# A change to a kernel

A Trainium2 kernel in Tile for eight cores. Each change is traced through the code before it is run; then its result is given, and at the end why.

## The inputs

From the reference program:

~~~python
kernel_name = 'mk_sandwich_d1_jaxref_r8_c62636'
~~~

The reference program's inputs, by name, type and shape, before any split over the cores:

~~~text
L0_attn_x: bfloat16 [16, 512, 128]
L0_attn_W_q: bfloat16 [128, 128]
L0_attn_b_q: bfloat16 [128]
L0_attn_W_k: bfloat16 [128, 128]
L0_attn_b_k: bfloat16 [128]
L0_attn_W_v: bfloat16 [128, 128]
L0_attn_b_v: bfloat16 [128]
L0_attn_W_o: bfloat16 [128, 128]
L0_attn_b_o: bfloat16 [128]
L0_attn_rel_k_table: bfloat16 [5, 8]
L0_attn_rel_v_table: bfloat16 [5, 8]
L0_ffn_router_w: bfloat16 [8, 128]
L0_ffn_router_bias: bfloat16 [8]
L0_ffn_sw1: bfloat16 [128, 256]
L0_ffn_sw3: bfloat16 [128, 256]
L0_ffn_sw2: bfloat16 [256, 128]
L0_ffn_ew1: bfloat16 [8, 128, 128]
L0_ffn_ew2: bfloat16 [8, 128, 128]
~~~

## The kernel

This version passes the check below.

~~~python
import concourse.bass as bass
from concourse import mybir
FP32 = mybir.dt.float32
BF = mybir.dt.bfloat16
AF = mybir.ActivationFunctionType
ALU = mybir.AluOpType
AX = mybir.AxisListType
H = 16
NE = 8
SCALE = 8.0 ** -0.5
EPS = 1e-5
LIMIT = 70.0
def input_shard_spec():
    return {"L0_attn_x": (("core_a", "core_b", "hbm"), None, None)}
def kernel(tc, ins, outs):
    nc = tc.nc
    out = outs[0]
    g = {k.replace("L0_attn_", "").replace("L0_ffn_", ""): v for k, v in ins.items()}
    from contextlib import ExitStack
    with ExitStack() as st:
        cpool = st.enter_context(tc.sbuf_pool(name="const", bufs=1))
        wk = st.enter_context(tc.sbuf_pool(name="work", bufs=3))
        ppool = st.enter_context(tc.sbuf_pool(name="probs", bufs=12))
        big = st.enter_context(tc.psum_pool(name="big", bufs=4))
        accp = st.enter_context(tc.psum_pool(name="accp", bufs=1))
        misc = st.enter_context(tc.psum_pool(name="misc", bufs=1))
        dpool = st.enter_context(tc.tile_pool(name="dram", bufs=1, space=bass.MemoryType.DRAM))
        def C(shape, dt, name):
            return cpool.tile(shape, dt, name=name)
        xt = C([128, 2, 512], BF, "xt")
        xall = C([128, 8, 1024], BF, "xall")
        okf = C([128, 8], BF, "okf")
        okall = C([128, 8, 8], BF, "okall")
        xv = g["x"][:, :, :].rearrange("b (t p) d -> p b t d", p=128)
        w = {n: C([128, 128], BF, n) for n in ("W_q", "W_k", "W_v", "W_o")}
        rowb = C([3, 128], BF, "rowb")
        rowr = C([NE, 128], BF, "rowr")
        tabs = C([10, 8], BF, "tabs")
        bv_rep = C([128, 128], BF, "bv_rep")
        rv0_rep = C([128, 8], BF, "rv0_rep")
        def load_x(lo, n):
            t = lo % 4
            nc.sync.dma_start(out=xt[:, lo // 4, 128 * t:128 * (t + n)].rearrange("p (t d) -> p t d", d=128),
                              in_=xv[:, lo // 4, t:t + n, :])
        def xtile(b, t):
            return xt[:, b, 128 * t:128 * t + 128]
        load_x(0, 2)
        nc.scalar.dma_start(out=tabs[0:5, :], in_=g["rel_k_table"][:, :])
        nc.sync.dma_start(out=rowb[1:2, :], in_=g["b_k"][:].unsqueeze(0))
        nc.scalar.dma_start(out=w["W_k"][:], in_=g["W_k"][:, :])
        nc.sync.dma_start(out=rowb[0:1, :], in_=g["b_q"][:].unsqueeze(0))
        nc.scalar.dma_start(out=tabs[5:10, :], in_=g["rel_v_table"][:, :])
        nc.sync.dma_start(out=rowb[2:3, :], in_=g["b_v"][:].unsqueeze(0))
        nc.scalar.dma_start(out=w["W_q"][:], in_=g["W_q"][:, :])
        load_x(2, 2)
        nc.scalar.dma_start(out=w["W_v"][:], in_=g["W_v"][:, :])
        nc.sync.dma_start(out=bv_rep[:], in_=g["b_v"][:].partition_broadcast(128))
        nc.scalar.dma_start(out=rv0_rep[:], in_=g["rel_v_table"][0, :].partition_broadcast(128))
        load_x(4, 4)
        nc.sync.dma_start(out=rowr[:], in_=g["router_w"][:, :])
        ident = C([128, 128], BF, "ident")
        nc.gpsimd.memset(ident[:], 0.0)
        nc.gpsimd.affine_select(out=ident[:], in_=ident[:], pattern=[[-1, 128]], compare_op=ALU.not_equal,
                                fill=1.0, base=0, channel_multiplier=1)
        neghalf = C([128, 8], FP32, "neghalf")
        nc.gpsimd.memset(neghalf[:], -0.5)
        hm = C([128, H], FP32, "hm")
        nc.gpsimd.memset(hm[:], 1.0)
        nc.gpsimd.affine_select(out=hm[:], in_=hm[:], pattern=[[-8, H]], compare_op=ALU.is_ge,
                                fill=0.0, base=0, channel_multiplier=1)
        nc.gpsimd.affine_select(out=hm[:], in_=hm[:], pattern=[[8, H]], compare_op=ALU.is_ge,
                                fill=0.0, base=7, channel_multiplier=-1)
        vaug = C([128, 8, H, 9], BF, "vaug")
        mneg = C([128, 128], BF, "mneg")
        dmy = C([128, 1], FP32, "dmy")
        tabx = C([10, H, 8], BF, "tabx")
        cols = C([128, 32], FP32, "cols")
        kb3 = C([128, 3], FP32, "kb3")
        def bias_columns():
            ps_c = misc.tile([128, 32], FP32, name="ps_c", tag="p0")
            nc.tensor.matmul(ps_c[:, 16:26], lhsT=tabx[:].rearrange("p h d -> p (h d)"),
                             rhs=ident[0:10, 0:10], start=True, stop=True)
            nc.tensor.matmul(ps_c[:, 8:11], lhsT=rowb[:], rhs=ident[0:3, 0:3], start=True, stop=True)
            nc.vector.tensor_copy(out=cols[:, 16:26], in_=ps_c[:, 16:26])
            nc.vector.tensor_copy(out=cols[:, 8:11], in_=ps_c[:, 8:11])
            nc.vector.tensor_scalar(out=kb3[:], in0=cols[:, 16:19], scalar1=cols[:, 9:10], scalar2=None, op0=ALU.add)
        def router_columns():
            ps_r = misc.tile([128, NE], FP32, name="ps_r", tag="p0")
            nc.tensor.matmul(ps_r[:], lhsT=rowr[:], rhs=ident[0:NE, 0:NE], start=True, stop=True)
            nc.vector.tensor_copy(out=cols[:, 0:8], in_=ps_r[:])
        rwT, vb3, kd = cols[:, 0:8], C([128, 3], FP32, "vb3"), C([128, 3], FP32, "kd")
        vb = C([128, H, 8], FP32, "vb")
        def late_constants():
            nc.gpsimd.tensor_tensor(out=vb[:], in0=bv_rep[:].rearrange("p (h d) -> p h d", d=8),
                                    in1=rv0_rep[:].unsqueeze(1).to_broadcast([128, H, 8]), op=ALU.add)
        sw1 = C([128, 256], BF, "sw1")
        sw3 = C([128, 256], BF, "sw3")
        sw2 = C([128, 2, 128], BF, "sw2")
        ew1 = C([128, NE, 128], BF, "ew1")
        ew2 = C([128, NE, 128], BF, "ew2")
        xt2 = C([128, 3, 2, 128], BF, "xt2")
        bo_rep = C([128, 128], BF, "bo_rep")
        rb_rep = C([128, NE], BF, "rb_rep")
        bones = C([128, H, 8], BF, "bones")
        pnum = C([128, H, 9], BF, "pnum")
        pden = C([128, H, 9], BF, "pden")
        identf = C([128, 128], FP32, "identf")
        sel = C([128, NE, 128], BF, "sel")
        ones = C([128, 128], BF, "ones")
        combs = C([128, 5, 2, 128], BF, "combs")
        comb = [combs[:, i, :, :] for i in range(5)]
        bos = C([128, 128], BF, "bos")
        sw2h = C([128, 2, 128], BF, "sw2h")
        rb2 = C([128, NE], FP32, "rb2")
        def early_constants():
            nc.gpsimd.memset(mneg[:], 0.0)
            nc.gpsimd.affine_select(out=mneg[:], in_=mneg[:], pattern=[[1, 128]], compare_op=ALU.is_ge, fill=-30000.0,
                                    base=-2, channel_multiplier=-1)
            nc.gpsimd.memset(ones[:], 1.0)
            nc.gpsimd.tensor_copy(out=identf[:], in_=ident[:])
            nc.gpsimd.tensor_copy(out=bones[:], in_=hm[:].unsqueeze(2).to_broadcast([128, H, 8]))
            nc.gpsimd.memset(pnum[:], 0.0)
            nc.gpsimd.affine_select(out=pnum[:, :, 0:8], in_=pnum[:, :, 0:8], pattern=[[-8, H], [-1, 8]],
                                    compare_op=ALU.not_equal, fill=1.0, base=0, channel_multiplier=1)
            nc.gpsimd.memset(pden[:], 0.0)
            nc.gpsimd.tensor_scalar(out=pden[:, :, 8], in0=hm[:], scalar1=0.125, scalar2=0.0, op0=ALU.mult, op1=ALU.add)
        def sel_constant():
            for e in range(NE):
                nc.gpsimd.tensor_copy(out=sel[:, e, :], in_=ident[:, e:e + 1].to_broadcast([128, 128]))
        def later_constants():
            nc.sync.dma_start(out=w["W_o"][:], in_=g["W_o"][:, :])
            nc.sync.dma_start(out=bo_rep[:], in_=g["b_o"][:].partition_broadcast(128))
            xp = g["x"][:, :, :].rearrange("b (u p i) d -> b u p i d", u=2, p=128, i=2)
            for j in range(3):
                nc.sync.dma_start(out=xt2[:, j, :, :], in_=xp[j // 2, j % 2])
            nc.sync.dma_start(out=rb_rep[:], in_=g["router_bias"][:].partition_broadcast(128))
            nc.sync.dma_start(out=sw1[:], in_=g["sw1"][:, :])
            nc.sync.dma_start(out=sw3[:], in_=g["sw3"][:, :])
            nc.sync.dma_start(out=sw2[:], in_=g["sw2"][:, :].rearrange("(c p) d -> p c d", p=128))
            nc.sync.dma_start(out=ew1[:], in_=g["ew1"][:, :, :].rearrange("e p h -> p e h"))
            nc.sync.dma_start(out=ew2[:], in_=g["ew2"][:, :, :].rearrange("e p h -> p e h"))
        def rel_columns():
            nc.vector.tensor_scalar(out=vb3[:], in0=cols[:, 21:24], scalar1=cols[:, 10:11], scalar2=None, op0=ALU.add)
            nc.vector.tensor_scalar(out=kd[:], in0=cols[:, 16:19], scalar1=cols[:, 16:17], scalar2=None,
                                    op0=ALU.subtract)
        def last_constants():
            nc.gpsimd.tensor_scalar(out=bos[:], in0=bo_rep[:], scalar1=1.0 / 128, scalar2=0.0, op0=ALU.mult, op1=ALU.add)
            nc.gpsimd.tensor_scalar(out=rb2[:], in0=rb_rep[:], scalar1=2.0, scalar2=0.0, op0=ALU.mult, op1=ALU.add)
            nc.gpsimd.tensor_scalar(out=sw2h[:], in0=sw2[:], scalar1=0.5, scalar2=0.0, op0=ALU.mult, op1=ALU.add)
        def rstd_of(mv, n, name):
            r = wk.tile([128, n], FP32, name=name + "_r")
            nc.vector.tensor_scalar(out=mv[:, :, 1], in0=mv[:, :, 1], scalar1=EPS, scalar2=None, op0=ALU.add)
            nc.gpsimd.tensor_tensor(out=r[:], in0=mv[:, :, 1], in1=neghalf[:, 0:n], op=ALU.pow)
            return r
        def ln_stats(srcs, name):
            n = len(srcs)
            stt = wk.tile([128, n, 6], FP32, name=name + "_st")
            mv = wk.tile([128, n, 2], FP32, name=name + "_mv")
            for i, s in enumerate(srcs):
                nc.vector.bn_stats(out=stt[:, i, :], in_=s)
            for i in range(n):
                nc.vector.bn_aggr(out=mv[:, i, :], in_=stt[:, i, :])
            return mv, rstd_of(mv, n, name)
        xnT = C([128, 2, 512], BF, "xnT")
        QT = C([128, 2, 512], BF, "QT")
        K0 = C([128, 2, 512], BF, "K0")
        kpad = [C([128, H, 512], BF, f"kpad{b}") for b in range(2)]
        numT = C([128, 2, 512], BF, "numT")
        denT = C([128, 2, 512], BF, "denT")
        def head(b, t0, nt):
            n, lo = 128 * nt, 128 * t0
            mv, r = ln_stats([xtile(b, t0 + i) for i in range(nt)], "ln1")
            yield
            xn = wk.tile([128, nt, 128], BF, name="xn")
            for i in range(nt):
                nc.vector.tensor_scalar(out=xn[:, i, :], in0=xtile(b, t0 + i), scalar1=mv[:, i, 0:1],
                                        scalar2=r[:, i:i + 1], op0=ALU.subtract, op1=ALU.mult)
            if b == 0 and t0 == 0:
                nc.vector.tensor_copy(out=tabx[:], in_=tabs[:].unsqueeze(1).to_broadcast([10, H, 8]))
            pt = misc.tile([128, nt, 128], BF, name="pt", tag="m")
            for i in range(nt):
                nc.tensor.transpose(pt[:, i, :], xn[:, i, :], ident[:])
            nc.vector.tensor_copy(out=xnT[:, b, lo:lo + n], in_=pt[:].rearrange("p a c -> p (a c)"))
            yield
            pk = misc.tile([128, n], FP32, name="pk", tag="p0")
            nc.tensor.matmul(pk[:], lhsT=w["W_k"][:], rhs=xnT[:, b, lo:lo + n], start=True, stop=True)
            pq = misc.tile([128, n], FP32, name="pq", tag="p1")
            nc.tensor.matmul(pq[:], lhsT=w["W_q"][:], rhs=xnT[:, b, lo:lo + n], start=True, stop=True)
            if t0 == 0 and b == 0:
                nc.scalar.activation(out=K0[:, b, lo:lo + n], in_=pk[:], func=AF.Identity, bias=kb3[:, 0:1])
            else:
                nc.vector.tensor_scalar(out=K0[:, b, lo:lo + n], in0=pk[:], scalar1=kb3[:, 0:1],
                                        scalar2=None, op0=ALU.add)
            nc.vector.tensor_scalar(out=QT[:, b, lo:lo + n], in0=pq[:], scalar1=cols[:, 8:9],
                                    scalar2=None, op0=ALU.add)
            yield
            pv = misc.tile([128, n], FP32, name="pv", tag="m")
            for i in range(nt):
                nc.tensor.matmul(pv[:, 128 * i:128 * i + 128], lhsT=xnT[:, b, lo + 128 * i:lo + 128 * i + 128],
                                 rhs=w["W_v"][:], start=True, stop=True)
            def values():
                nc.vector.tensor_tensor(out=vaug[:, 4 * b + t0:4 * b + t0 + nt, :, 0:8],
                                        in0=pv[:].rearrange("p (t h d) -> p t h d", t=nt, d=8),
                                        in1=vb[:].unsqueeze(1).to_broadcast([128, nt, H, 8]), op=ALU.add)
            if b == 1:
                values()
            for h in range(H):
                if b == 0:
                    nc.vector.tensor_scalar(out=kpad[b][:, h, lo:lo + n], in0=K0[:, b, lo:lo + n],
                                            scalar1=hm[:, h:h + 1], scalar2=None, op0=ALU.mult)
                else:
                    nc.sync.dma_start(out=kpad[b][8 * h:8 * h + 8, h, lo:lo + n],
                                      in_=K0[8 * h:8 * h + 8, b, lo:lo + n])
                if h == 7 and b == 0:
                    values()
                    yield
        def diag(b, lo, n):
            l1 = max(lo, 1)
            z = l1 - lo
            T = wk.tile([128, 2, n], BF, name="T")
            if z:
                nc.gpsimd.memset(T[:, 1, 0:1], 0.0)
            e = nc.vector
            e.scalar_tensor_tensor(out=T[:, 0, :], in0=K0[:, b, lo:lo + n], scalar=kd[:, 2:3],
                                   in1=QT[:, b, lo:lo + n], op0=ALU.add, op1=ALU.mult)
            e.scalar_tensor_tensor(out=T[:, 1, z:n], in0=K0[:, b, l1 - 1:lo + n - 1], scalar=kd[:, 1:2],
                                   in1=QT[:, b, l1:lo + n], op0=ALU.add, op1=ALU.mult)
            pc = misc.tile([128, 2, n], FP32, name="pc", tag="m")
            for j in range(2):
                nc.tensor.matmul(pc[:, j, :], lhsT=bones[:].rearrange("p h d -> p (h d)"), rhs=T[:, j, :],
                                 start=True, stop=True)
            yield
            E = wk.tile([128, 2, n], BF, name="E")
            nc.scalar.activation(out=E[:], in_=pc[:], func=AF.Exp, scale=SCALE)
            if z:
                nc.gpsimd.memset(E[:, 1, 0:1], 0.0)
            pv = misc.tile([128, 2, n], FP32, name="pvd", tag="m")
            nc.tensor.matmul(pv[:, 0, :], lhsT=w["W_v"][:], rhs=xnT[:, b, lo:lo + n], start=True, stop=True)
            nc.tensor.matmul(pv[:, 1, z:n], lhsT=w["W_v"][:], rhs=xnT[:, b, l1 - 1:lo + n - 1], start=True, stop=True)
            t1 = wk.tile([128, n], BF, name="t1")
            if z:
                nc.gpsimd.memset(t1[:, 0:1], 0.0)
            nc.vector.scalar_tensor_tensor(out=t1[:, z:n], in0=pv[:, 1, z:n], scalar=vb3[:, 1:2], in1=E[:, 1, z:n],
                                           op0=ALU.add, op1=ALU.mult)
            nu = numT[:, b, lo:lo + n]
            nc.vector.scalar_tensor_tensor(out=nu, in0=pv[:, 0, :], scalar=vb3[:, 2:3], in1=E[:, 0, :],
                                           op0=ALU.add, op1=ALU.mult)
            nc.vector.tensor_tensor(out=nu, in0=nu, in1=t1[:], op=ALU.add)
            nc.vector.tensor_tensor(out=denT[:, b, lo:lo + n], in0=E[:, 0, :], in1=E[:, 1, :], op=ALU.add)
        units = [(0, 0, 2), (0, 256, 2), (1, 0, 2), (1, 256, 1), (1, 384, 1)]
        def attn_steps(b, q0, nt):
            t0 = q0 // 128
            steps = []
            for gp in range(2):
                h8 = range(8 * gp, 8 * gp + 8)
                if nt == 1:
                    steps += [[(h, kb, q0, 128) for h in h8] for kb in range(t0, -1, -1)]
                    continue
                wide = [[(4 * hg + i, kb, q0, 256) for i in range(4)] for hg in (2 * gp, 2 * gp + 1)
                        for kb in range(t0 + 1)]
                tri = [[(h, t0 + 1, q0 + 128, 128) for h in h8]]
                steps += wide + tri
            if nt == 1:
                steps = [s for kb in range(t0 + 1) for s in (steps[kb], steps[t0 + 1 + kb])]
            steps = [s[i * len(s) // 2:(i + 1) * len(s) // 2] for s in steps for i in range(2)]
            if nt == 1 or t0 == 0:
                return steps
            mixed = []
            for gp in range(2):
                mine = [s for s in steps if s[0][0] // 8 == gp]
                plain = [s for s in mine if s[0][1] < t0]
                diags = [s for s in mine if s[0][1] >= t0]
                first = 2 if gp == 0 and b == 0 else 0
                mixed += plain[:first]
                plain = plain[first:]
                while diags or plain:
                    mixed += diags[:1] + plain[:1]
                    diags, plain = diags[1:], plain[1:]
            return mixed
        last_mask = [None]
        def scores(b, step):
            wd = step[0][3]
            S = big.tile([128, 512], FP32, name="S", tag="S")
            rel = step[0][2] - 128 * step[0][1]
            per = 512 // wd
            tri = rel == 0 and wd == 128
            if tri:
                nc.tensor.matmul(S[:], lhsT=ident[:], rhs=mneg[:].unsqueeze(1).to_broadcast([128, 4, 128]), start=True,
                                 stop=False, skip_group_check=True)
            for i, (h, kb, q0, _) in enumerate(step):
                nc.tensor.matmul(S[:, i * wd:(i + 1) * wd], lhsT=kpad[b][:, h, 128 * kb:128 * kb + 128],
                                 rhs=QT[:, b, q0:q0 + wd], start=not tri, stop=True, skip_group_check=True)
            P = ppool.tile([128, 512], BF, name="P")
            ex = nc.scalar.activation(out=P[:], in_=S[:], func=AF.Exp, scale=SCALE)
            if rel <= 128 and not tri:
                cut = min(wd, 129) if rel == 0 else 1
                Pb = P[:].rearrange("p (n w) -> p n w", w=wd)[:, :, 0:cut]
                last_mask[0] = nc.gpsimd.affine_select(out=Pb, in_=Pb, pattern=[[0, per], [1, cut]], compare_op=ALU.is_ge,
                                                       fill=0.0, base=rel - 2, channel_multiplier=-1)
            return P, ex
        def weigh(b, u0, step, P, acc, first):
            wd = step[0][3]
            for i, (h, kb, q0, _) in enumerate(step):
                for o in range(0, wd, 128):
                    nc.tensor.matmul(acc[:, (q0 + o - u0) // 128, h, :], lhsT=P[:, i * wd + o:i * wd + o + 128],
                                     rhs=vaug[:, 4 * b + kb, h, :], start=first, stop=False, skip_group_check=True)
                    first = False
        def finish_acc(b, q0, nt, acc):
            for qt in range(nt):
                q = q0 + 128 * qt
                nc.tensor.matmul(acc[:, qt, :, :], lhsT=numT[:, b, q:q + 128], rhs=pnum[:], start=False,
                                 stop=False, skip_group_check=True)
                nc.tensor.matmul(acc[:, qt, :, :], lhsT=denT[:, b, q:q + 128], rhs=pden[:], start=False,
                                 stop=(qt == nt - 1), skip_group_check=True)
            rc = wk.tile([128, nt, H], FP32, name="rc")
            O = wk.tile([128, nt, H, 8], BF, name="O")
            with tc.high_priority():
                nc.vector.reciprocal(out=rc[:], in_=acc[:, :, :, 8])
                nc.vector.tensor_tensor(out=O[:], in0=acc[:, :, :, 0:8],
                                        in1=rc[:].unsqueeze(3).to_broadcast([128, nt, H, 8]), op=ALU.mult)
            return O
        def transposed(src, nt, tag, dt=BF, idt=None):
            pt = misc.tile([128, nt, 128], dt, name="pt2", tag=tag)
            for i in range(nt):
                nc.tensor.transpose(pt[:, i, :], src[:, i, :], (idt or ident)[:])
            return pt
        def ptag(j):
            return "m" if j == 4 else f"p{j % 2}"
        def silu(j, f):
            n, tag, xhT = 128 * units[j][2], ptag(j), f["xhT"]
            nt = units[j][2]
            gs = cpool.tile([128, 2, n], BF, name=f"gs{j}")
            cc = 2 // nt
            for c in range(0, 2, cc):
                p1 = misc.tile([128, 2, cc, n], FP32, name="p1", tag=tag)
                for k, ws in enumerate((sw1, sw3)):
                    for d in range(cc):
                        nc.tensor.matmul(p1[:, k, d, :], lhsT=ws[:, 128 * (c + d):128 * (c + d) + 128], rhs=xhT[:],
                                         start=True, stop=True)
                th = wk.tile([128, cc, n], BF, name="th")
                nc.scalar.activation(out=th[:], in_=p1[:, 0, :, :], func=AF.Tanh, scale=0.5)
                uu = wk.tile([128, cc, n], BF, name="uu")
                nc.vector.scalar_tensor_tensor(out=uu[:], in0=th[:], scalar=1.0, in1=p1[:, 0, :, :], op0=ALU.add,
                                               op1=ALU.mult)
                nc.vector.tensor_tensor(out=gs[:, c:c + cc, :], in0=uu[:], in1=p1[:, 1, :, :], op=ALU.mult)
            f["gs"] = gs
        def post(j, O, f, xres=None):
            b, q0, nt = units[j]
            n = 128 * nt
            tag = ptag(j)
            if xres is None:
                xres = xt2[:, j, :, :] if nt == 2 else xtile(b, q0 // 128).unsqueeze(1)
            pt = transposed(O[:].rearrange("p a h d -> p a (h d)"), nt, tag)
            OT = wk.tile([128, n], BF, name="OT")
            nc.vector.tensor_copy(out=OT[:], in_=pt[:].rearrange("p a c -> p (a c)"))
            yield
            pa = misc.tile([128, nt, 128], FP32, name="pa", tag=tag)
            for i in range(nt):
                nc.tensor.matmul(pa[:, i, :], lhsT=OT[:, i::nt], rhs=w["W_o"][:], start=True, stop=False)
                nc.tensor.matmul(pa[:, i, :], lhsT=ones[:], rhs=bos[:], start=False, stop=True)
            mv, r = ln_stats([pa[:, i, :] for i in range(nt)], "lna")
            yield
            x1 = cpool.tile([128, nt, 128], FP32, name=f"x1_{j}")
            for i in range(nt):
                nc.vector.scalar_tensor_tensor(out=x1[:, i, :], in0=pa[:, i, :], scalar=r[:, i:i + 1],
                                               in1=xres[:, i, :], op0=ALU.mult, op1=ALU.add)
            mr = cpool.tile([128, nt], FP32, name=f"mr_{j}")
            for i in range(nt):
                nc.vector.scalar_tensor_tensor(out=mr[:, i:i + 1], in0=mv[:, i, 0:1], scalar=-1.0, in1=r[:, i:i + 1],
                                               op0=ALU.mult, op1=ALU.mult)
            mv2, r2 = ln_stats([x1[:, i, :] for i in range(nt)], "lnb")
            yield
            xf = wk.tile([128, nt, 128], FP32, name="xf")
            for i in range(nt):
                nc.vector.tensor_scalar(out=xf[:, i, :], in0=x1[:, i, :], scalar1=mv2[:, i, 0:1],
                                        scalar2=r2[:, i:i + 1], op0=ALU.subtract, op1=ALU.mult)
            pt = transposed(xf, nt, tag, FP32, identf)
            xfT = wk.tile([128, n], FP32, name="xfT")
            (nc.vector.tensor_copy if j < 4 else nc.scalar.copy)(out=xfT[:], in_=pt[:].rearrange("p a c -> p (a c)"))
            xhT = cpool.tile([128, n], BF, name=f"xhT{j}")
            nc.vector.tensor_copy(out=xhT[:], in_=xfT[:] if j < 4 else pt[:].rearrange("p a c -> p (a c)"))
            yield
            pl = misc.tile([128, nt, NE], FP32, name="pl", tag=tag)
            for i in range(nt):
                nc.tensor.matmul(pl[:, i, :], lhsT=xfT[:, 128 * i:128 * i + 128], rhs=rwT[:], start=True, stop=True)
            t = wk.tile([128, nt, NE], FP32, name="t")
            nc.scalar.activation(out=t[:], in_=pl[:], func=AF.Tanh, scale=0.5)
            ss = wk.tile([128, nt, NE], FP32, name="ss")
            nc.vector.tensor_tensor(out=ss[:], in0=t[:], in1=rb2[:].unsqueeze(1).to_broadcast([128, nt, NE]), op=ALU.add)
            s = wk.tile([128, nt, NE], FP32, name="s")
            nc.vector.tensor_scalar(out=s[:], in0=t[:], scalar1=0.5, scalar2=0.5, op0=ALU.mult, op1=ALU.add)
            m8 = wk.tile([128, nt, 8], FP32, name="m8")
            for i in range(nt):
                nc.vector.max(out=m8[:, i, :], in_=ss[:, i, :])
            den = wk.tile([128, nt], FP32, name="den")
            sm = wk.tile([128, nt, NE], FP32, name="sm")
            for i in range(nt):
                nc.vector.scalar_tensor_tensor(out=sm[:, i, :], in0=ss[:, i, :], scalar=m8[:, i, 1:2], in1=s[:, i, :],
                                               op0=ALU.is_ge, op1=ALU.mult, accum_out=den[:, i:i + 1])
            yield
            alt = wk.tile([128, nt, 2], FP32, name="alt")
            for c, v in enumerate((0.5, 1e30)):
                nc.vector.tensor_scalar(out=alt[:, :, c], in0=den[:], scalar1=1e-9, scalar2=v, op0=ALU.is_le,
                                        op1=ALU.mult)
            de = wk.tile([128, nt], FP32, name="de")
            nc.vector.scalar_tensor_tensor(out=de[:], in0=den[:], scalar=1e-9, in1=alt[:, :, 1], op0=ALU.add,
                                           op1=ALU.add)
            nc.vector.reciprocal(out=de[:], in_=de[:])
            ma = wk.tile([128, nt, NE], FP32, name="ma")
            cb = comb[j]
            for i in range(nt):
                nc.vector.tensor_scalar(out=ma[:, i, :], in0=ss[:, i, :], scalar1=m8[:, i, 1:2],
                                        scalar2=alt[:, i, 0:1], op0=ALU.is_ge, op1=ALU.mult)
            for i in range(nt):
                nc.vector.scalar_tensor_tensor(out=cb[:, i, 0:NE], in0=sm[:, i, :], scalar=de[:, i:i + 1],
                                               in1=ma[:, i, :], op0=ALU.mult, op1=ALU.add)
            yield
            cT = cpool.tile([128, n], BF, name=f"cT{j}")
            nc.vector.tensor_copy(out=cT[:], in_=transposed(cb, nt, tag)[:].rearrange("p a c -> p (a c)"))
            crep = None
            if nt == 2:
                scr = dpool.tile([NE, n], BF, name=f"scr{j}")
                nc.sync.dma_start(out=scr[:], in_=cT[0:NE, :])
                crep = cpool.tile([128, NE, n], BF, name=f"crep{j}")
                nc.sync.dma_start(out=crep[:], in_=scr[:].partition_broadcast(128))
            f.update(x1=x1, mr=mr, xhT=xhT, cT=cT, crep=crep)
            if nt == 2:
                yield
                silu(j, f)
        def ffn(j, f, res):
            b, q0, nt = units[j]
            n = 128 * nt
            x1, mr, xhT, cT, crep = [f[k] for k in ("x1", "mr", "xhT", "cT", "crep")]
            tag = ptag(j)
            G = wk.tile([128, NE, n], BF, name="G")
            if "gs" not in f:
                silu(j, f)
                yield
            ne = 512 // n
            for e0 in range(0, NE, ne):
                es = slice(e0, e0 + ne)
                pe = big.tile([128, ne, n], FP32, name="pe", tag="S")
                for e in range(ne):
                    nc.tensor.matmul(pe[:, e, :], lhsT=ew1[:, e0 + e, :], rhs=xhT[:], start=True, stop=True)
                hh = wk.tile([128, ne, n], BF, name="hh")
                nc.scalar.activation(out=hh[:], in_=pe[:], func=AF.Gelu)
                if crep is None:
                    pcb = big.tile([128, ne, n], FP32, name="pcb", tag="S")
                    for e in range(ne):
                        nc.tensor.matmul(pcb[:, e, :], lhsT=sel[:, e0 + e, :], rhs=cT[:], start=True, stop=True)
                    nc.vector.tensor_tensor(out=G[:, es, :], in0=hh[:], in1=pcb[:], op=ALU.mult)
                else:
                    nc.vector.tensor_tensor(out=G[:, es, :], in0=hh[:], in1=crep[:, es, :], op=ALU.mult)
                if e0 + ne == NE // 2 or e0 + ne == NE:
                    yield
            gs = f["gs"]
            if j < 2:
                py = accp.tile([128, nt, 128], FP32, name="py", tag="acc")
            else:
                py = misc.tile([128, nt, 128], FP32, name="pyl", tag=tag)
            for i in range(nt):
                for c in range(2):
                    nc.tensor.matmul(py[:, i, :], lhsT=gs[:, c, 128 * i:128 * i + 128], rhs=sw2h[:, c, :],
                                     start=(c == 0), stop=False)
                for e in range(NE):
                    nc.tensor.matmul(py[:, i, :], lhsT=G[:, e, 128 * i:128 * i + 128], rhs=ew2[:, e, :],
                                     start=False, stop=(e == NE - 1))
            with tc.high_priority():
                mv, r = ln_stats([py[:, i, :] for i in range(nt)], "lnc")
            yield
            with tc.high_priority():
                k = wk.tile([128, nt], FP32, name="k")
                for i in range(nt):
                    nc.vector.scalar_tensor_tensor(out=k[:, i:i + 1], in0=mv[:, i, 0:1], scalar=r[:, i:i + 1],
                                                   in1=mr[:, i:i + 1], op0=ALU.mult, op1=ALU.subtract, reverse1=True)
                yy = wk.tile([128, nt, 128], FP32, name="yy")
                for i in range(nt):
                    nc.scalar.activation(out=yy[:, i, :], in_=py[:, i, :], func=AF.Identity, scale=r[:, i:i + 1],
                                         bias=k[:, i:i + 1])
                nc.gpsimd.tensor_tensor(out=res[:], in0=yy[:], in1=x1[:], op=ALU.add)
        bnd = C([128, 4], FP32, "bnd")
        prod = C([128, 1], BF, "prod")
        okmin = C([128, 1], BF, "okmin")
        unsafe = C([1, 1], mybir.dt.int32, "unsafe")
        def amax(o, i):
            nc.vector.tensor_reduce(out=o, in_=i, axis=AX.X, op=ALU.max, apply_absolute_value=True)
        def score_bound():
            nc.gpsimd.memset(okf[:], 0.0)
            mx = C([128, 8], FP32, "mx")
            for i, src in enumerate((QT, K0)):
                for b in range(2):
                    amax(mx[:, 2 * i + b:2 * i + b + 1], src[:, b, :])
                    yield
                nc.vector.tensor_tensor(out=bnd[:, i:i + 1], in0=mx[:, 2 * i:2 * i + 1],
                                        in1=mx[:, 2 * i + 1:2 * i + 2], op=ALU.max)
            amax(bnd[:, 2:3], kd[:, 1:3])
            nc.vector.scalar_tensor_tensor(out=prod[:], in0=bnd[:, 1:2], scalar=bnd[:, 2:3], in1=bnd[:, 0:1],
                                           op0=ALU.add, op1=ALU.mult)
            yield
            pb = misc.tile([128, 1], FP32, name="pb", tag="m")
            nc.tensor.matmul(pb[:], lhsT=bones[:].rearrange("p h d -> p (h d)"), rhs=prod[:], start=True, stop=True)
            nc.vector.tensor_scalar(out=okf[:, 0:1], in0=pb[:], scalar1=SCALE, scalar2=LIMIT, op0=ALU.mult,
                                    op1=ALU.is_le)
            yield
        def gather(cc, dst, src, sem):
            cc.remote_dma_broadcast_einops(dst[:], src, remote_sem=cc.sems[sem], repeat="R p f -> S p R f")
            yield
        def judge(cc):
            for t, sem in ((xall, 5), (okall, 6)):
                cc.wait_inc(cc.sems[sem], 16, acquire=[t[:]])
            nc.vector.tensor_reduce(out=okmin[:], in_=okall[:, :, 0], axis=AX.X, op=ALU.min)
            pn = misc.tile([1, 1], FP32, name="pn", tag="p1")
            nc.tensor.matmul(pn[:], lhsT=okmin[:], rhs=ones[:, 0:1], start=True, stop=True)
            nc.vector.tensor_scalar(out=unsafe[:], in0=pn[:], scalar1=127.5, scalar2=None, op0=ALU.is_lt)
        def true_max_path(sp):
            xr = xall[:].rearrange("p r c -> p (r c)")
            band = sp.tile([128, 3, 4, 512], BF, name="band")
            nc.gpsimd.memset(band[:], 0.0)
            for k, (op, fill) in enumerate(((ALU.not_equal, 1.0), (ALU.not_equal, 1.0), (ALU.is_ge, -1e30))):
                nc.gpsimd.affine_select(out=band[:, k], in_=band[:, k], pattern=[[128, 4], [-1, 512]], compare_op=op,
                                        fill=fill, base=-1 if k == 1 else 0, channel_multiplier=1)
            rv = sp.tile([128, 5, 8], BF, name="rv")
            nc.sync.dma_start(out=rv[:], in_=g["rel_v_table"][:, :].partition_broadcast(128))
            dv = sp.tile([128, 2, 8], FP32, name="dv")
            nc.vector.tensor_tensor(out=dv[:], in0=rv[:, 1:3, :], in1=rv[:, 0:1, :].to_broadcast([128, 2, 8]),
                                    op=ALU.subtract)
            kd2 = sp.tile([128, 2], BF, name="kd2")
            nc.vector.tensor_copy(out=kd2[:], in_=kd[:, 1:3])
            with tc.For_i(0, 16) as ib:
                xc = sp.tile([128, 4, 128], BF, name="xc")
                nc.vector.tensor_copy(out=xc[:].rearrange("p t d -> p (t d)"), in_=xr[:, bass.ds(ib * 512, 512)])
                mv, r = ln_stats([xc[:, i, :] for i in range(4)], "ln1")
                xn = sp.tile([128, 4, 128], BF, name="sxn")
                for i in range(4):
                    nc.vector.tensor_scalar(out=xn[:, i, :], in0=xc[:, i, :], scalar1=mv[:, i, 0:1],
                                            scalar2=r[:, i:i + 1], op0=ALU.subtract, op1=ALU.mult)
                xT = sp.tile([128, 512], BF, name="sxT")
                nc.vector.tensor_copy(out=xT[:], in_=transposed(xn, 4, "m")[:].rearrange("p a c -> p (a c)"))
                qk = sp.tile([128, 2, 512], BF, name="qk")
                for i, (wn, bias) in enumerate((("W_q", cols[:, 8:9]), ("W_k", kb3[:, 0:1]))):
                    pq = misc.tile([128, 512], FP32, name="spq", tag="p0")
                    nc.tensor.matmul(pq[:], lhsT=w[wn][:], rhs=xT[:], start=True, stop=True)
                    nc.vector.tensor_scalar(out=qk[:, i, :], in0=pq[:], scalar1=bias, scalar2=None, op0=ALU.add)
                pv = misc.tile([128, 4, 128], FP32, name="spv", tag="m")
                for i in range(4):
                    nc.tensor.matmul(pv[:, i, :], lhsT=xT[:, 128 * i:128 * i + 128], rhs=w["W_v"][:], start=True,
                                     stop=True)
                va = sp.tile([128, 4, 128], BF, name="va")
                nc.vector.tensor_tensor(out=va[:], in0=pv[:], in1=vb[:].rearrange("p h d -> p (h d)").unsqueeze(1)
                                        .to_broadcast([128, 4, 128]), op=ALU.add)
                yout = sp.tile([128, 4, 128], BF, name="yout")
                for qt in range(4):
                    O = sp.tile([128, 1, H, 8], BF, name="sO")
                    for h in range(H):
                        qm = wk.tile([128, 128], BF, name="qm")
                        nc.vector.tensor_scalar(out=qm[:], in0=qk[:, 0, 128 * qt:128 * qt + 128],
                                                scalar1=hm[:, h:h + 1], scalar2=None, op0=ALU.mult)
                        S = big.tile([128, 512], FP32, name="sS", tag="S")
                        nc.tensor.matmul(S[:], lhsT=qm[:], rhs=qk[:, 1, :], start=True, stop=True)
                        pc = misc.tile([128, 2], FP32, name="spc", tag="m")
                        nc.tensor.matmul(pc[:], lhsT=qm[:], rhs=kd2[:], start=True, stop=True)
                        s1 = sp.tile([128, 512], FP32, name="s1")
                        c2 = wk.tile([128, 2], FP32, name="c2")
                        nc.vector.tensor_copy(out=c2[:], in_=pc[:])
                        nc.vector.scalar_tensor_tensor(out=s1[:], in0=band[:, 0, qt, :], scalar=c2[:, 1:2], in1=S[:],
                                                       op0=ALU.mult, op1=ALU.add)
                        nc.vector.scalar_tensor_tensor(out=s1[:], in0=band[:, 1, qt, :], scalar=c2[:, 0:1],
                                                       in1=s1[:], op0=ALU.mult, op1=ALU.add)
                        nc.vector.tensor_tensor(out=s1[:], in0=s1[:], in1=band[:, 2, qt, :], op=ALU.add)
                        m = wk.tile([128, 1], FP32, name="smax")
                        nc.vector.tensor_reduce(out=m[:], in_=s1[:], axis=AX.X, op=ALU.max)
                        nc.vector.tensor_scalar(out=m[:], in0=m[:], scalar1=-SCALE, scalar2=None, op0=ALU.mult)
                        P = sp.tile([128, 4, 128], BF, name="sP")
                        den = wk.tile([128, 1], FP32, name="sden")
                        nc.scalar.activation(out=P[:].rearrange("p a c -> p (a c)"), in_=s1[:], func=AF.Exp,
                                             scale=SCALE, bias=m[:], accum_out=den[:])
                        pe = wk.tile([128, 2], FP32, name="spe")
                        for i in range(2):
                            nc.vector.scalar_tensor_tensor(out=s1[:], in0=P[:].rearrange("p a c -> p (a c)"),
                                                           scalar=1.0, in1=band[:, 1 - i, qt, :], op0=ALU.mult,
                                                           op1=ALU.mult, accum_out=pe[:, i:i + 1])
                        PT = sp.tile([128, 4, 128], BF, name="sPT")
                        nc.vector.tensor_copy(out=PT[:], in_=transposed(P, 4, "p0")[:])
                        pa = accp.tile([128, 8], FP32, name="spa", tag="acc")
                        for kb in range(4):
                            nc.tensor.matmul(pa[:], lhsT=PT[:, kb, :], rhs=va[:, kb, 8 * h:8 * h + 8],
                                             start=(kb == 0), stop=(kb == 3))
                        o1 = wk.tile([128, 8], FP32, name="so1")
                        nc.vector.scalar_tensor_tensor(out=o1[:], in0=dv[:, 0, :], scalar=pe[:, 0:1], in1=pa[:],
                                                       op0=ALU.mult, op1=ALU.add)
                        nc.vector.scalar_tensor_tensor(out=o1[:], in0=dv[:, 1, :], scalar=pe[:, 1:2], in1=o1[:],
                                                       op0=ALU.mult, op1=ALU.add)
                        nc.vector.reciprocal(out=den[:], in_=den[:])
                        nc.vector.tensor_scalar(out=O[:, 0, h, :], in0=o1[:], scalar1=den[:], scalar2=None,
                                                op0=ALU.mult)
                    fs = {}
                    for _ in chain(post(4, O, fs, xc[:, qt:qt + 1, :]), ffn(4, fs, yout[:, qt:qt + 1, :])):
                        pass
                nc.sync.dma_start(out=out[bass.ds(ib, 1), :, :].rearrange("b (t p) d -> p (b t) d", p=128),
                                  in_=yout[:])
        res = [C([128, nt, 128], BF, f"res{j}") for j, (b, q0, nt) in enumerate(units)]
        every = [C([128, 8, 128 * nt], BF, f"every{j}") for j, (b, q0, nt) in enumerate(units)]
        f = [{} for _ in units]
        done = object()
        def zero_kpad1():
            for h in range(H):
                (nc.vector if h < 6 or 8 <= h < 11 else nc.gpsimd).memset(kpad[1][:, h, :], 0.0)
                yield
        def chain(*gens):
            for gen in gens:
                yield from gen
        def urgent(gen, offset=None):
            while True:
                with tc.high_priority(offset):
                    if next(gen, done) is done:
                        return
                yield
        def call(fn):
            fn()
            yield
        def advance(live):
            for e in list(live):
                if next(e[0], done) is done:
                    live.remove(e)
        heads = [head(0, 0, 2), head(0, 2, 2), head(1, 0, 4)]
        nc.gpsimd.memset(dmy[:], 0.0)
        nc.scalar.activation(out=dmy[:], in_=dmy[:], func=AF.Exp)
        zeros = zero_kpad1()
        with tc.manual_schedule(engines={mybir.EngineType.DVE}):
            for _ in range(8):
                next(zeros)
            next(heads[0])
            for _ in range(3):
                next(zeros)
            nc.gpsimd.memset(vaug[:, :, :, 8:9], 1.0)
            for _ in zeros:
                pass
            late_constants()
            next(heads[0])
            bias_columns()
            for _ in range(2):
                next(heads[0])
            next(heads[1])
            for _ in heads[0]:
                pass
            next(heads[1])
            next(heads[1])
        early_constants()
        def zero_combs():
            nc.gpsimd.memset(combs[:], 0.0)
        plan = [(j, s, i == 0, i == len(st) - 1) for j, (b, q0, nt) in enumerate(units)
                for st in [attn_steps(b, q0, nt)] for i, s in enumerate(st)]
        begins = [next(k for k, p in enumerate(plan) if p[0] == j) for j in range(5)]
        def paced(gen):
            while True:
                with tc.issue_after(last_mask[0].ins):
                    if next(gen, done) is done:
                        return
                yield
        extra = [(0, call(later_constants)), (0, urgent(heads[1])),
                 (8, chain(call(rel_columns), diag(0, 0, 256))), (10, heads[2]), (13, call(router_columns)),
                 (11, paced(call(last_constants))), (13, paced(call(zero_combs))), (28, paced(call(sel_constant))),
                 (begins[1] + 10, diag(0, 256, 256)), (begins[2] - 8, diag(1, 0, 256)),
                 (begins[3] - 4, diag(1, 256, 256))]
        LAG = 4
        live, held, acc = [], {}, None
        def share(cc, j):
            cc.remote_dma_broadcast_einops(every[j][:], res[j][:].rearrange("p a d -> p (a d)"),
                                           remote_sem=cc.sems[j], repeat="R p f -> S p R f")
            cc.wait_inc(cc.sems[j], 16, acquire=[every[j][:]])
            yield
        with tc.collective(replica_groups=[list(range(8))], shared_outs=[e[:] for e in every + [xall, okall]],
                           sems=7) as cc:
            for k in range(len(plan) + LAG):
                if k < len(plan):
                    j, step, _, _ = plan[k]
                    held[k] = scores(units[j][0], step)
                if k == len(plan) - 1:
                    le = held[k][1]
                    with tc.issue_after(le.ins):
                        nc.scalar.activation(out=dmy[:], in_=dmy[:], func=AF.Gelu)
                if k >= LAG:
                    j, step, first, last = plan[k - LAG]
                    b, q0, nt = units[j]
                    if first:
                        acc = accp.tile([128, nt, H, 9], FP32, name="acc", tag="acc")
                    weigh(b, q0, step, held.pop(k - LAG)[0], acc, first)
                    if last:
                        live.append((post(j, finish_acc(b, q0, nt, acc), f[j]), 2))
                live += [(gen, 1) for at, gen in extra if at == k]
                if k == 10:
                    live.append((gather(cc, xall, xt[:].rearrange("p b c -> p (b c)"), 5), 1))
                if k == 44:
                    live.append((chain(score_bound(), gather(cc, okall, okf[:], 6)), 1))
                for e in list(live):
                    if (k % 2 or e[1] == 2) and next(e[0], done) is done:
                        live.remove(e)
            with tc.issue_after(le.ins):
                last = [urgent(gen) for gen, _ in live[-1:]]
                live[-1] = (last[0], 1)
                rest = chain(*[chain(ffn(j, f[j], res[j]), share(cc, j)) for j in range(4)])
                while live:
                    advance(live)
                    next(rest, None)
                    next(rest, None)
                live = [(rest, 1), (chain(urgent(ffn(4, f[4], res[4])), share(cc, 4)), 1)]
                while live:
                    advance(live)
            judge(cc)
        oA = out[:, :, :].rearrange("(r b) (u p i) d -> b u p r (i d)", r=8, u=2, p=128, i=2)
        oB = out[:, :, :].rearrange("(r b) (t p) d -> b t p r d", r=8, p=128)
        for j in range(3):
            nc.sync.dma_start(out=oA[j // 2, j % 2], in_=every[j][:])
        for j in range(3, 5):
            nc.sync.dma_start(out=oB[1, j - 1], in_=every[j][:])
        flag = nc.values_load(unsafe[:], min_val=0, max_val=1)
        with tc.If(flag != 0):
            with tc.sbuf_pool(name="slow", bufs=1) as sp:
                true_max_path(sp)
~~~

## The check

Each version is built for the chip and then run in the instruction-level simulator with its race detector on. The run must end, and the outputs must be finite and agree with the reference within bounds. A version can fail by a data race, a semaphore race, a deadlock, NaN or inf, wrong values, a read of memory that it has not written, or a refusal by the build. The simulator fills memory that was never written with NaN and refuses most reads of bytes that still belong to an earlier tile. Tile gives a tile its slot at its first write; tiles of one tag take their slots in the order in which the code first writes them, while other ready work may be reordered; a deadlock over slots is found when the kernel is built.

## Change 1, to the kernel above

~~~diff
--- before.py
+++ after.py
@@ -332,7 +332,7 @@
             gs = cpool.tile([128, 2, n], BF, name=f"gs{j}")
             cc = 2 // nt
             for c in range(0, 2, cc):
-                p1 = misc.tile([128, 2, cc, n], FP32, name="p1", tag=tag)
+                p1 = big.tile([128, 2, cc, n], FP32, name="p1", tag="S")
                 for k, ws in enumerate((sw1, sw3)):
                     for d in range(cc):
                         nc.tensor.matmul(p1[:, k, d, :], lhsT=ws[:, 128 * (c + d):128 * (c + d) + 128], rhs=xhT[:],
@@ -424,9 +424,6 @@
                 crep = cpool.tile([128, NE, n], BF, name=f"crep{j}")
                 nc.sync.dma_start(out=crep[:], in_=scr[:].partition_broadcast(128))
             f.update(x1=x1, mr=mr, xhT=xhT, cT=cT, crep=crep)
-            if nt == 2:
-                yield
-                silu(j, f)
         def ffn(j, f, res):
             b, q0, nt = units[j]
             n = 128 * nt
@@ -486,13 +483,19 @@
             nc.vector.tensor_reduce(out=o, in_=i, axis=AX.X, op=ALU.max, apply_absolute_value=True)
         def score_bound():
             nc.gpsimd.memset(okf[:], 0.0)
-            mx = C([128, 8], FP32, "mx")
+            fold = C([128, 2, 512], BF, "fold")
             for i, src in enumerate((QT, K0)):
-                for b in range(2):
-                    amax(mx[:, 2 * i + b:2 * i + b + 1], src[:, b, :])
-                    yield
-                nc.vector.tensor_tensor(out=bnd[:, i:i + 1], in0=mx[:, 2 * i:2 * i + 1],
-                                        in1=mx[:, 2 * i + 1:2 * i + 2], op=ALU.max)
+                with tc.issue_after(last_mask[0].ins):
+                    nc.gpsimd.tensor_tensor(out=fold[:, i, :], in0=src[:, 0, :], in1=src[:, 1, :], op=ALU.abs_max)
+                yield
+            for i in range(2):
+                with tc.issue_after(last_mask[0].ins):
+                    nc.gpsimd.tensor_tensor(out=fold[:, i, 0:256], in0=fold[:, i, 0:256], in1=fold[:, i, 256:512],
+                                            op=ALU.abs_max)
+                yield
+            for i in range(2):
+                amax(bnd[:, i:i + 1], fold[:, i, 0:256])
+                yield
             amax(bnd[:, 2:3], kd[:, 1:3])
             nc.vector.scalar_tensor_tensor(out=prod[:], in0=bnd[:, 1:2], scalar=bnd[:, 2:3], in1=bnd[:, 0:1],
                                            op0=ALU.add, op1=ALU.mult)
~~~

### Trace

1. The hunks in order.
 - silu: `p1` leaves `misc` (tag p0, p1 or m) for `big`, tag "S", four PSUM slots.
 - post: the closing `yield` and `silu(j, f)` for nt == 2 go away, so `gs0` to `gs2` get their writer elsewhere.
 - score_bound: `mx` and four DVE reduces over 512 columns become a BF tile `fold` [128, 2, 512], four GpSimd `abs_max` instructions under `tc.issue_after(last_mask[0].ins)`, and two reduces over 256 columns into `bnd[:, 0:2]`.

2. Does `p1` fit a bank? For nt = 2, cc = 1 and n = 256: 2·1·256·4 = 2048 bytes. For nt = 1, cc = 2 and n = 128: 2·2·128·4 = 2048 bytes. Each is exactly one bank, like `S` and `pe`. Banks in all: 4 for big, 1 for acc, and p0, p1 and m make 8.

3. Does `p1` hold valid data within its bank? Each (k, d) region gets one `start=True, stop=True` matmul. The Trainium skill's PSUM page says that `first_mm` clears written-bits over the bank but not the data. No region is accumulated into again, so the clearing by a later region costs nothing. For nt = 1, four 128-column matmuls fill all 512 columns; for nt = 2, two of 256 do. Tanh reads `p1[:, 0]`, and DVE reads `p1[:, 0]` and `p1[:, 1]`, all written.

4. Who now writes gs for j = 0, 1, 2 before `py`? `if "gs" not in f:` is true at the first trip of `ffn(j)`, so silu runs there and ends in `f["gs"] = gs`. Then `gs = f["gs"]` is read after the expert loop. It needs `xhT`, which `f.update(...)` still publishes. In the slow path `fs` never had gs after post(4), so nothing moves there except the tag.

5. Are the f entries there when each ffn starts? Step counts per unit are 12, 28, 12, 12, 16, total 80, with begins 0, 12, 40, 52, 64. post(3) enters at k = 63 + 4 = 67 and advances on every k, needing seven trips; k runs to 83. Units 0 to 2 enter at 15, 43 and 55. All four are exhausted before `rest` starts, one trip earlier than before for nt = 2. post(4) enters at k = 83 and is finished by `advance(live)` before ffn(4) is advanced.

6. Can tag S deadlock? In ffn(0) the code writes p1 (c = 0), p1 (c = 1), then pe four times. Each p1 is written by PE and read by Tanh and two DVE instructions within the same generator trip, with no yield between. Each pe is consumed by Gelu, and pcb by the G multiply, likewise within a trip.
 All scores S tiles precede these in code, and their Exps precede or equal `le`. The edge from `issue_after(le.ins)` puts Tanh behind `le`; `le` needs only its own S matmuls and a P slot. A P slot is released by weigh, which is already traced.
 For ffn(4), interleaved and urgent, p1(4) waits only for earlier S tiles, whose readers do not wait for anything of ffn(4). G, th and uu have three slots each, and the G tiles of `rest` are used in sequence beside one for j = 4. No cycle forms.

7. Does the new yield in ffn(0..2) disturb a misc tag? Post(4) holds m, while py uses acc for j < 2, p0 for 2, p1 for 3, m for 4. silu no longer takes any of them, so a wait disappears rather than arrives. The read-before-reuse ordering of `p1` against the Exp readers of the same bank is covered by Tile's release tracking.

8. Is `last_mask[0]` set when score_bound first runs? The generator enters at k = 44 and runs first at k = 45. Wide steps of unit 0 at k = 0 have rel = 0 and wd = 256, so the select was created long before. The edge is from a later Pool instruction to an earlier one on the same engine, which points forward only.

9. Are the reads of QT and K0 written by k = 45? heads[0] finishes in the prologue, heads[1] starts at k = 0, heads[2] at k = 10; with odd-k trips heads[2] is through by about k = 19. The three calls cover [0, 256), [256, 512) for b = 0 and [0, 512) for b = 1. `fold[:, i, :]` covers 512 columns, so the 256-column fold reads written bytes, and the in-place output matches in0 exactly.

10. Are the values the same? abs_max of two bf16 values is one of their magnitudes, exact in bf16. The second fold takes non-negative inputs. `amax` over 256 columns gives the maximum over both batches, the same `bnd[:, i]` as before. `bnd[:, 2:3]` and `prod` are untouched.

11. Are the operands legal on GpSimd? All are SBUF, 128 partitions, same dtype; no PSUM is involved. The engine already runs tensor_tensor with `pow`, `add`; the Trainium skill does not say whether `abs_max` is accepted there, which leaves some risk of refusal.

12. Does score_bound still finish in time? There are now six yields before prod, then two, then the gather's: about ten trips at odd k from 45, ending near 65 < 84. So `live[-1]` is still post(4), and the okall gather is issued before judge. `pb` in tag m comes near k = 59, after diag(1, 256), which began at 48.

13. SBUF space. With 32-byte rounding: const 127,200 bytes including 2,048 for fold; work at most 15,520 × 3 = 46,560; probs 12,288; slow 24,000. The sum is 210,048. The Trainium skill gives about 208 KiB usable, 212,992 bytes, so roughly 2.9 KB remains; mx gave back 32.

14. Forecast: no ordering, value or slot fault emerges. The riskiest new accesses are the GpSimd `abs_max` instructions and the narrow SBUF margin; the riskiest moved one is gs, closed by `if "gs" not in f:`. The version should pass, with a build refusal as the remaining doubt.

Verdict before the run: it passes the check (chance of passing: 82 in 100).

### Result

The version was refused by the build.

~~~text
AssertionError: tensor_tensor on nc.gpsimd: abs_max with in0 dt.bfloat16, in1 dt.bfloat16 and out dt.bfloat16 has no Pool-engine datapath: with a floating-point out the Pool engine runs only pow, or add, subtract and mult on floating-point inputs (neuron-cc: NCC_IBIR766 "the Pool engine only supports pow/add/subtract/mult for float TensorTensor", or NCC_IXCG966 / NCC_IXCG083 when in0 is a 32- or 64-bit integer); use nc.vector.tensor_tensor
~~~

## Trying a fix

The message refuses a `tensor_tensor` on `nc.gpsimd` with `abs_max` and bf16 inputs and output: for a floating-point output Pool runs only pow, add, subtract and mult. Step 11 left this acceptance as a doubt. Change 1 brings in two such calls in `score_bound`: the fold of `src[:, 0, :]` with `src[:, 1, :]`, and the in-place fold of `fold[:, i, 0:256]` with `fold[:, i, 256:512]`. Both loops run twice, so four instructions are illegal, and curing one line would only expose the other. The repair needs an engine with the operation. None of Pool's four operations is a maximum, so both folds go to `nc.vector`, as the message proposes. `issue_after` draws edges only on the mask's engine, Pool, so the two blocks lose their purpose.

~~~diff
--- before.py
+++ after.py
@@ -486,11 +486,9 @@
             fold = C([128, 2, 512], BF, "fold")
             for i, src in enumerate((QT, K0)):
-                with tc.issue_after(last_mask[0].ins):
-                    nc.gpsimd.tensor_tensor(out=fold[:, i, :], in0=src[:, 0, :], in1=src[:, 1, :], op=ALU.abs_max)
+                nc.vector.tensor_tensor(out=fold[:, i, :], in0=src[:, 0, :], in1=src[:, 1, :], op=ALU.abs_max)
                 yield
             for i in range(2):
-                with tc.issue_after(last_mask[0].ins):
-                    nc.gpsimd.tensor_tensor(out=fold[:, i, 0:256], in0=fold[:, i, 0:256], in1=fold[:, i, 256:512],
-                                            op=ALU.abs_max)
+                nc.vector.tensor_tensor(out=fold[:, i, 0:256], in0=fold[:, i, 0:256], in1=fold[:, i, 256:512],
+                                        op=ALU.abs_max)
                 yield
             for i in range(2):
~~~

No `abs_max` remains on Pool. The Vector folds read SBUF operands that all start at partition 0, and the two 256-column reduces and the ten trips of `score_bound` stay. Space is unchanged: 127,200 bytes of const and about 210,048 in all, under about 208 KiB. The build stopped before anything later was tested, so the move of `p1` to tag S or the narrow space could still show a second fault. Both counts hold, so a pass is likely. Chance of passing: 87 in 100.

The patched version stopped with an error in the simulator.

~~~text
concourse.bass_interp.WorkerFailure: Worker process crashed during simulation: 1 (exit code 1), 2 (exit code 1), 3 (exit code 1), 4 (exit code 1), 5 (exit code 1), 6 (exit code 1), 7 (exit code 1), 8 (exit code 1)
Worker 1 raised NotImplementedError: DVE TensorTensor out=[dt.bfloat16@fold_1055_set:[[1024, 128], [1, 512]]] in=[dt.bfloat16@QT_180_set:[[1024, 128], [1, 512]], dt.bfloat16@QT_180_set+512:[[1024, 128], [1, 512]]] op=AluOpType.abs_max  update:S[DVE_88]++1 layer=timed_kernel: abs_max has no VectorE implementation on trn2 (neuron-cc rejects it); use GpSimd
(The other workers' errors are in this exception's `raised`, and on stderr.)
~~~

### A second try, on top of the first

The run shows that the first fault is gone from the build but its patch fell short: the suggested `nc.vector` has no `abs_max` either. The new message names the DVE TensorTensor writing `fold` from `QT` and `QT+512`, that is batches 0 and 1 at i = 0. Its hint to use GpSimd contradicts the build's refusal for floating-point outputs, so this two-tensor fold has no engine. The second `abs_max` line has the same slip and was not reached. The repair must order magnitudes with legal operations. Pool can do mult: one product of `src` with itself removes the signs. Vector can then fold with `ALU.max`, and reduce 256 columns. `bnd` needs its square root back: Pool's pow with `neghalf`, then a reciprocal. This keeps Pool's share and the narrow reduces, which a return to wide reduces would lose.

~~~diff
--- before.py
+++ after.py
@@ -486,13 +486,15 @@
             fold = C([128, 2, 512], BF, "fold")
             for i, src in enumerate((QT, K0)):
-                nc.vector.tensor_tensor(out=fold[:, i, :], in0=src[:, 0, :], in1=src[:, 1, :], op=ALU.abs_max)
+                with tc.issue_after(last_mask[0].ins):
+                    nc.gpsimd.tensor_tensor(out=fold[:], in0=src[:], in1=src[:], op=ALU.mult)
                 yield
-            for i in range(2):
-                nc.vector.tensor_tensor(out=fold[:, i, 0:256], in0=fold[:, i, 0:256], in1=fold[:, i, 256:512],
-                                        op=ALU.abs_max)
+                nc.vector.tensor_tensor(out=fold[:, 0, :], in0=fold[:, 0, :], in1=fold[:, 1, :], op=ALU.max)
+                nc.vector.tensor_tensor(out=fold[:, 0, 0:256], in0=fold[:, 0, 0:256], in1=fold[:, 0, 256:512],
+                                        op=ALU.max)
                 yield
-            for i in range(2):
-                amax(bnd[:, i:i + 1], fold[:, i, 0:256])
+                amax(bnd[:, i:i + 1], fold[:, 0, 0:256])
                 yield
+            nc.gpsimd.tensor_tensor(out=bnd[:, 0:2], in0=bnd[:, 0:2], in1=neghalf[:, 0:2], op=ALU.pow)
+            nc.vector.reciprocal(out=bnd[:, 0:2], in_=bnd[:, 0:2])
             amax(bnd[:, 2:3], kd[:, 1:3])
             nc.vector.scalar_tensor_tensor(out=prod[:], in0=bnd[:, 1:2], scalar=bnd[:, 2:3], in1=bnd[:, 0:1],
~~~

No `abs_max` remains. `mult` and `pow` are among the four operations the build named, and `ALU.max` already stood in the original `score_bound`. `fold` keeps its 2,048 bytes and now serves QT and then K0; Tile orders that reuse. There are still ten trips. New risks are the bf16 rounding of the squares, about 0.2 percent after the root, and an infinity in between if a row is all zero. Chance of passing: 86 in 100.

The patched version passed the check.

The passing run confirms that squaring on Pool and `ALU.max` on Vector build and keep the outputs within bounds; the patched version was not run on a chip. It cures the fault. It gives up the exact bound and Pool's share of both folds.

## Why change 1 failed

The deciding rule comes from the build's message: a Pool `tensor_tensor` with a floating-point `out` runs `pow`, or `add`, `subtract` and `mult` on floating-point inputs. Before the change the elementwise maximum was an `ALU.max` on `nc.vector`, and magnitudes came from `tensor_reduce` with `apply_absolute_value=True`, so no two-tensor `abs_max` existed.

The first try's run gives the second rule: on trn2 the Vector engine has no `abs_max` for a TensorTensor either. Each message sends the reader to the engine that the other rules out for these bf16 tiles, so a suggested engine is not proof that it has the operation.

The passing patch splits the operation. Squares lose the sign, their order is that of the magnitudes, and `ALU.max` folds them. `pow` with `neghalf`, then a reciprocal, returns `bnd` to magnitudes before `kd` is added, up to rounding.

On a chip. The build refuses this version, so no program exists and nothing reaches a chip.

The trace in hindsight. Step 11 reached the right instructions and rightly left "some risk of refusal", but it let "The engine already runs tensor_tensor with `pow`, `add`" carry over to `abs_max`, though an engine accepting two operations says nothing about a third. The false step is 14: its "The version should pass" kept refusal only as "the remaining doubt".

The printed code gave a hint: every Pool `tensor_tensor` in the passing kernel uses `ALU.add` or `ALU.pow`, while the elementwise `ALU.max` in the old `score_bound` sat on `nc.vector`. The full rule had to be known from the builder, and the Vector engine's gap from the simulator.

Step 9 is off: `heads[1]` does not start at `k` = 0. The prologue advances it three times, which already writes its `K0` and `QT` columns; its conclusion survives. The thin SBUF margin of step 13 did not show as a fault: the patched version keeps `fold` at 2,048 bytes and passed.

To carry over. When a change moves an elementwise floating-point operation onto `nc.gpsimd.tensor_tensor`, check the exact operation and dtypes against `pow`, `add`, `subtract` and `mult`; other operations already accepted there, such as `pow`, are no evidence for `abs_max`. Check the engine that a refusal suggests in the same way before moving the operation to it.
